# A change to a kernel

A Trainium2 kernel in raw Bass. Each change is traced through the code before it is run; then its result is given, and at the end why.

## The inputs

The reference program's inputs, by name, type and shape:

~~~text
x: float32 [12500, 64]
src: int32 [200000]
dst: int32 [200000]
edge_attr_64: float32 [200000, 64]
edge_type_8: int32 [200000]
edge_weight: float32 [200000]
node_type_4: int32 [12500]
L0_gnn_W1: float32 [64, 64]
L0_gnn_b1: float32 [64]
L0_gnn_W2: float32 [64, 64]
L0_gnn_b2: float32 [64]
L1_gnn_W1: float32 [64, 128]
L1_gnn_b1: float32 [128]
L1_gnn_W2: float32 [128, 64]
L1_gnn_b2: float32 [64]
L2_gnn_W0: float32 [64, 64]
L2_gnn_att0: float32 [1, 128]
L2_gnn_beta0: float32 [1]
L2_gnn_b0: float32 [64]
L2_gnn_W1: float32 [64, 64]
L2_gnn_att1: float32 [1, 128]
L2_gnn_beta1: float32 [1]
L2_gnn_b1: float32 [64]
L2_gnn_rW1: float32 [64, 64]
L2_gnn_rb1: float32 [64]
L2_gnn_rW2: float32 [64, 64]
L2_gnn_rb2: float32 [64]
L3_gnn_k_lin: float32 [4, 64, 64]
L3_gnn_q_lin: float32 [4, 64, 64]
L3_gnn_v_lin: float32 [4, 64, 64]
L3_gnn_a_lin: float32 [4, 64, 64]
L3_gnn_rel_att: float32 [8, 64, 64]
L3_gnn_rel_msg: float32 [8, 64, 64]
L3_gnn_rel_pri: float32 [8]
L3_gnn_skip: float32 [4]
~~~

## The kernel

This version passes the check below. Parts that the changes do not touch are left out, as marked.

~~~python
from contextlib import ExitStack
import concourse.bass as bass
from concourse import mybir
ALU = mybir.AluOpType
ACT = mybir.ActivationFunctionType
AX = mybir.AxisListType
F32 = mybir.dt.float32
BF16 = mybir.dt.bfloat16
I16 = mybir.dt.int16
I32 = mybir.dt.int32
U32 = mybir.dt.uint32
P = 128
C = 4
GE = P * C
N, E, F = 12500, 200000, 64
NT, NR = 4, 8
FULL = E // GE
STEPS = 8
GROUPS = -(-(FULL + 1) // STEPS) * STEPS
TAIL = E - GE
OVER = (FULL + 1) * GE - E
WIN = -(-N // P)
ND = -(-(N + P) // P) * P
OFF_IDLE = N
# ... lines 25 to 30 stand in the diff
CHUNKS = N // CH
BIG = 2.0 ** 99
LN_EPS = 1e-5
SM_EPS = 1e-16
COS_EPS2 = 1e-16
SLOPE = 0.2
def build(nc, io, out):
    with ExitStack() as ctx:
# ... lines 39 to 49 left out
            phase_sems.clear()
        def dram(name, shape, dt=F32):
            return nc.dram_tensor(name, shape, dt).ap()
        x1_d, x2_d, x3_d, h1_d, h2_d = (dram(f"{n}_d", (N, F)) for n in ("x1", "x2", "x3", "h1", "h2"))
        src_d = dram("src_d", (GROUPS + 1, P, C), I32)
        rel_d = dram("rel_d", (GROUPS + 1, P, C), I32)
# ... lines 56 to 62 stand in the diff
        stat_d = dram("stat_d", (ND, 3 * 4), BF16)
        stash_d = dram("stash_d", (GROUPS + 1, P, C * (F + 2)))
        reltab_d = dram("reltab_d", (NR * N, 2 * F))
        trash_d = dram("trash_d", (P, C * (F + 2)))
        acc = sb("acc", [P, ND])
        top = sb("top", [P, ND])
        iota16 = sb("iota16", [P, ND], I16)
        dstf = sb("dstf", [P, GROUPS * C + C])
        gate = sb("gate", [P, GROUPS * C + C])
        logit = sb("logit", [P, GROUPS * C + C])
        ecos = sb("ecos", [P, GROUPS * C + C])
        ident = sb("ident", [P, P])
        work = sb("work", [P, 5440])
        rows = [sb(f"rows{k}", [P, C, 2 * F]) for k in range(RING)]
        pay = [sb(f"pay{k}", [P, C, F + 1]) for k in range(RING)]
        dwin = [sb(f"dwin{k}", [P, 3 * (F + 2)], BF16) for k in range(RING)]
        idx = [sb(f"idx{k}", [P, C], I32) for k in range(RING)]
# ... lines 80 to 83 left out
        onehot = [work[:, k * 512:(k + 1) * 512].rearrange("p (c n) -> p c n", c=C) for k in range(RING)]
        turned = [work[:, 2048 + k * 256:2048 + (k + 1) * 256].bitcast(BF16) for k in range(RING)]
        block_ = [work[:, 3072 + k * 256:3072 + (k + 1) * 256].bitcast(BF16) for k in range(RING)]
# ... lines 87 to 103 left out
        def grouped(x):
            return x[0:FULL * GE].rearrange("(g p c) -> p g c", p=P, c=C)
        def tail(x):
            return x[TAIL:E].rearrange("(p c) -> p c", c=C)
        loaded, made, stored, sched = (sem(n) for n in ("loaded", "made", "prep_stored", "sched_stored"))
        acted, pooled, summed = sem("prep_acted"), sem("prep_pooled"), sem("steps_summed")
        cols = C * GROUPS
        raw_i = [top[:, k * 2048:k * 2048 + cols].bitcast(I32) for k in range(4)]
        raw_f = [acc[:, k * 2048:k * 2048 + cols] for k in range(6)]
        QP = GROUPS // 4
        spans = top[0:QP, 8192:8192 + 2048].bitcast(I32).rearrange("p (g e) -> p g e", g=4)
        spansf = acc[0:QP, 10240:10240 + 2048].rearrange("p (g e) -> p g e", g=4)
        lo, hi, nwin = small[0:QP, 0:4], small[0:QP, 4:8], small[0:QP, 8:12]
# ... lines 117 to 123 stand in the diff
        ones = small[:, 40:41]
        prod64 = work[0:64, 3072:3136]
        sg = wts[:, wcols["skip"][0]:wcols["beta"][1]]
        rel_made, windows_made, counts_made, total_made = (sem(n) for n in ("rel_made", "windows_made", "counts_made", "total_made"))
        with nc.Block() as block:
            loads = []
            @block.sync
            def _(sp):
                def load(dst, src):
                    loads.append(1)
                    sp.dma_start(dst, src).then_inc(loaded, 16)
                for k, name in enumerate(("dst", "src", "edge_weight", "edge_type_8")):
                    t = raw_i[k] if name != "edge_weight" else raw_f[5]
                    load(t[:, 0:C * FULL].rearrange("p (g c) -> p g c", c=C), grouped(io[name]))
                    for g in range(FULL, GROUPS):
                        load(t[:, C * g:C * g + C], tail(io[name]))
                full4 = FULL // 4
                load(spans[0:full4, :, :], io["dst"][0:full4 * 4 * GE].rearrange("(p g e) -> p g e", g=4, e=GE))
                for g in range(full4 * 4, GROUPS):
                    a = min(g * GE, TAIL)
                    load(spans[g // 4:g // 4 + 1, g % 4, :], io["dst"][a:a + GE].rearrange("(p e) -> p e", p=1))
                sp.wait_ge(pooled, 1)
                for name, key, k in (("W01", "L0_gnn_W1", 64), ("W02", "L0_gnn_W2", 64), ("W12", "L1_gnn_W2", 128),
                                     ("R1", "L2_gnn_rW1", 64), ("R2", "L2_gnn_rW2", 64)):
                    load(wt(name, k), io[key])
                load(wts[0:64, wcols["W11"][0]:wcols["W11"][1]], io["L1_gnn_W1"])
                load(wts[64:128, wcols["W11"][0]:wcols["W11"][1]], io["L1_gnn_W1"])
# ... lines 151 to 158 left out
                for t in range(NT):
                    a = wcols["skip"][0] + t // 2
                    load(wts[64 * (t % 2):64 * (t % 2) + 64, a:a + 1], io["L3_gnn_skip"][t:t + 1].partition_broadcast(64))
                for i, key in enumerate(("L2_gnn_beta0", "L2_gnn_beta1")):
                    a = wcols["beta"][0] + i
                    load(wts[:, a:a + 1], io[key].partition_broadcast(P))
                for name, key in (("b02", "L0_gnn_b2"), ("b12", "L1_gnn_b2"), ("bg0", "L2_gnn_b0"), ("bg1", "L2_gnn_b1"),
                                  ("rb2", "L2_gnn_rb2")):
                    load(bs(name), io[key].partition_broadcast(P))
                for name, key in (("att0", "L2_gnn_att0"), ("att1", "L2_gnn_att1")):
                    load(bs(name, 64), io[key].rearrange("a b -> (a b)").partition_broadcast(64))
                for name, key, k in (("b01", "L0_gnn_b1", 64), ("b11", "L1_gnn_b1", 128), ("rb1", "L2_gnn_rb1", 64)):
                    load(bs(name, k), io[key].rearrange("(a b) -> a b", b=1))
                sp.wait_ge(rel_made, 1)
                sp.dma_start(src_d[0:GROUPS].rearrange("g p c -> p g c"), raw_i[1].rearrange("p (g c) -> p g c", c=C)).then_inc(stored, 16)
                sp.dma_start(rel_d[0:GROUPS].rearrange("g p c -> p g c"), raw_i[2].rearrange("p (g c) -> p g c", c=C)).then_inc(stored, 16)
                sp.wait_ge(pooled, 2)
                sp.dma_start(iota_d.rearrange("(p a) b -> p (a b)", p=P), iota_i).then_inc(stored, 16)
                for d in (src_d, rel_d):
                    sp.dma_start(d[GROUPS], zero_i[:, 0:C]).then_inc(stored, 16)
                sp.dma_start(sched_d.rearrange("(p a) b -> p a b", p=P), idle).then_inc(stored, 16)
                sp.dma_start(dsttab_d[N:ND, :].rearrange("(p a) b -> p a b", p=(ND - N) // 2), dpad[0:(ND - N) // 2, :, :]).then_inc(stored, 16)
                sp.dma_start(stat_d[N:ND, :].rearrange("(p a) b -> p a b", p=(ND - N) // 2), dpad[0:(ND - N) // 2, :, 0:12]).then_inc(stored, 16)
                sp.wait_ge(windows_made, 1)
                sp.dma_start(base_d.rearrange("(p a) b -> p (a b)", p=QP), lo_i).then_inc(stored, 16)
                sp.dma_start(nwin_d.rearrange("(p a) b -> p (a b)", p=QP), hi_i).then_inc(stored, 16)
                sp.wait_ge(total_made, 1)
                sp.dma_start(iters_d, total_i).then_inc(stored, 16)
                sp.wait_ge(stored, 16 * 11)
# ... lines 188 to 195 stand in the diff
                nc.gpsimd.iota(iota16[:], pattern=[[1, ND]], base=0, channel_multiplier=0)
                nc.gpsimd.memset(ident[:], 0.0)
                nc.gpsimd.iota(iota_i, pattern=[[1, ND // P]], base=0, channel_multiplier=ND // P).then_inc(pooled, 1)
                pool.wait_ge(pooled, 2)
                nc.gpsimd.affine_select(out=ident[:], in_=ident[:], compare_op=ALU.not_equal, fill=1.0, base=0,
                                        pattern=[[-1, P]], channel_multiplier=1).then_inc(pooled, 1)
            @block.vector
            def _(dve):
                V = nc.vector
                add, mul = ALU.add, ALU.mult
# ... lines 206 to 210 left out
                def show(ins, signal):
                    ins.then_inc(signal, 1)
                    dve.wait_ge(signal, 1)
                dve.wait_ge(loaded, 16 * len(loads))
                dve.wait_ge(pooled, 3)
                link(V.tensor_copy(dstf[:, 0:cols], raw_i[0]))
                link(V.memset(dstf[0:OVER // C, C * FULL:C * FULL + C], -1.0))
                link(V.memset(dstf[:, C * (FULL + 1):], -1.0))
                link(V.tensor_copy(raw_f[1], raw_i[1]))
                link(V.tensor_copy(raw_f[2], raw_i[3]))
                link(V.scalar_tensor_tensor(raw_f[1], raw_f[2], float(N), raw_f[1], mul, add))
                show(V.tensor_copy(raw_i[2], raw_f[1]), rel_made)
                link(V.tensor_scalar(gate[:, 0:cols], raw_f[5], 4.0, -0.25, ALU.min, mul))
# ... lines 224 to 241 left out
                for i in range(2):
                    g, a = wcols[f"G{i}"][0], wcols[f"U{i}"][0]
                    att = bs(f"att{i}", 64)
                    for h in range(2):
                        link(V.tensor_tensor(prod64, wts[0:64, g:g + 64], att[:, 64 * h:64 * h + 64], mul))
                        link(V.tensor_reduce(wts[0:64, a + h:a + h + 1], prod64, AX.X, add))
# ... lines 248 to 250 left out
                link(V.tensor_tensor(ra, ra, wt("pri").unsqueeze(2).to_broadcast([64, NR, F]), mul))
                dve.wait_ge(acted, 1)
                link(V.tensor_scalar(sg, sg, 1.0, None, add))
                link(V.reciprocal(sg, sg))
                for i in range(2):
                    m, b = wcols["mix"][0] + 2 * i, wcols["beta"][0] + i
                    link(V.tensor_copy(wts[:, m + 1:m + 2], wts[:, b:b + 1]))
                    link(V.tensor_scalar(wts[:, m:m + 1], wts[:, b:b + 1], -1.0, 1.0, mul, add))
# ... lines 259 to 267 left out
                nc.scalar.activation(sg, sg, ACT.Exp, scale=-1.0).then_inc(acted, 1)
        with nc.Block() as block:
            @block.sync
            def _(sp):
                steps_n = sp.value_load(iters_d[0:1, 1:2], min_val=GROUPS, max_val=GROUPS * WIN)
# ... lines 273 to 281 stand in the diff
                    with sp.Fori(0, GROUPS) as g:
                        first = sp.value_load(base_d[bass.ds(g, 1), :], min_val=0, max_val=N - 1)
                        count = sp.value_load(nwin_d[bass.ds(g, 1), :], min_val=1, max_val=WIN)
                        with sp.Fori(0, count) as w:
# ... lines 286 to 296 stand in the diff
        def sweep(tag, kind, table=None, index_d=None):
            expand = kind in ("gat", "mix", "hgt")
            online = kind in ("gat", "hgt")
            R = {"sum": F, "sum_attr": 2 * F, "gat": 2, "mix": F + 1, "hgt": F + 1}[kind]
            width = {"sum": F, "sum_attr": F, "gat": F + 2, "mix": F + 2, "hgt": 2 * F}[kind]
            dw = 4 if kind == "mix" else F + 2
            L = dict(onehot=0, turned=0, turn_copied=0, blocked=0, expanded=0,
                     products=1, cos_summed=1, logit_summed=1, cos_scaled=1, leaky=1, cos_kept=1, masked=1, scored=1, spread=1,
                     max_found=2, max_hi=2, max_rest=2, max_mid=2, max_split=2, max_row=2, max_edge=2, fall=2, top_moved=2,
                     shifted=2, exped=2, relus=2, factors=2, paid=2, summed_=2, new_scaled=3, old_scaled=3, added=3)
            if kind in ("sum", "sum_attr"):
                L = dict(onehot=0, summed_=0, added=1)
            if kind == "mix":
                L = dict(onehot=0, turned=0, turn_copied=0, expanded=0, below=1, cos_part=1, gate_kept=1, shifted=1, exped=1,
                         gat_part=2, fused=2, weighed=2, gated=2, paid=3, summed_=3, added=4)
            S = {n: psem(f"{tag}_{n}") for n in L}
            s_idx = [psem(f"{tag}_idx{k}") for k in range(RING)]
            s_rows = [psem(f"{tag}_rows{k}") for k in range(RING)]
            s_dwin = [psem(f"{tag}_dwin{k}") for k in range(RING)] if expand else None
            s_attr = [psem(f"{tag}_attr{k}") for k in range(RING)] if kind == "sum_attr" else None
            s_stash = [psem(f"{tag}_stash{k}") for k in range(RING)] if kind == "gat" else None
            pool_cleared, dve_cleared = psem(f"{tag}_pool_cleared"), psem(f"{tag}_dve_cleared")
            last_rows = "scored" if kind == "gat" else "paid" if kind in ("mix", "hgt") else "summed_"
            by_target = stat_d if kind == "mix" else dsttab_d
            def rowv(k):
                if kind in ("sum", "sum_attr"):
                    return rows[k][:, :, 0:F]
                flat = rows[k][:].rearrange("p c f -> p (c f)")
                return flat[:, 0:C * width].rearrange("p (c f) -> p c f", c=C)
            turn_b, exp_b, sum_b = bank[0:2], bank[2:4], bank[6:8]
            spread_b, max_b = bank[4], bank[5]
            def w(eng, t, mine, name, ring=0):
                eng.wait_ge(S[name], t[0] + (t[1] - L[mine] + L[name] + 1 + PRIME - ring))
            def landed(eng, sem_, i, u, lag, per=16):
                eng.wait_ge(sem_, i * (per * (STEPS // RING)) + ((u - lag) // RING + 1) * per + 16)
            def prime(eng, *names):
# ... lines 333 to 365 stand in the diff
            @block.sync
            def _(sp):
                sp.wait_ge(pool_cleared, 1)
                sp.wait_ge(dve_cleared, 1)
                for k in range(RING):
                    if expand:
                        sp.dma_start(dwin[k][:, 0:3 * dw], by_target[0:P, :]).then_inc(s_dwin[k], 16)
                    if kind == "mix":
                        sp.dma_start(rowv(k), stash_d[k].rearrange("p (c f) -> p c f", c=C)).then_inc(s_rows[k], 16)
                    if kind == "gat":
                        sp.wait_ge(s_rows[k], 16)
                        sp.dma_start(stash_d[GROUPS].rearrange("p (c f) -> p c f", c=C), rowv(k)).then_inc(s_stash[k], 16)
                        sp.wait_ge(s_stash[k], 16)
                for k in range(RING):
                    if expand:
                        sp.wait_ge(s_dwin[k], 16)
                    if kind == "mix":
# ... lines 383 to 419 stand in the diff
                        sp.nop(nofuse=True)
            @block.gpsimd
            def _(pool):
                if online:
                    nc.gpsimd.memset(top[0:R, :], -BIG)
                if expand:
# ... lines 426 to 435 left out
                for k in range(RING):
                    nc.gpsimd.dma_start(rowv(k), table[0:P * C, :].rearrange("(p c) f -> p c f", c=C)).then_inc(s_rows[k], 16)
                n = rounds(pool)
                with pool.Fori(0, n) as i:
                    i4 = pool.snap(i * STEPS)
                    for u in range(STEPS):
                        k = u % RING
                        pool.wait_ge(s_idx[k], i * (16 * (STEPS // RING)) + (u // RING + 1) * 16)
                        pool.wait_ge(S[last_rows], i4 + (u + L[last_rows] + 1 + PRIME - RING))
                        if kind == "gat":
                            landed(pool, s_stash[k], i, u, 1)
                        landed(pool, s_rows[k], i, u, RING, 64)
                        pool.nop(nofuse=True)
                        for c in range(C):
                            nc.gpsimd.indirect_dma_start(
                                out=rowv(k)[:, c, :], out_offset=None, in_=table,
                                in_offset=bass.IndirectOffsetOnAxis(ap=idx[k][:, c:c + 1].bitcast(U32), axis=0)).then_inc(s_rows[k], 16)
# ... lines 453 to 455 left out
            def _(pe):
# ... lines 457 to 460 left out
                with pe.Fori(0, n) as i:
                    i4 = pe.snap(i * STEPS)
                    for u in range(STEPS):
# ... lines 464 to 472 left out
                        if online:
# ... lines 474 to 478 left out
                            pe.transpose(max_b[0:R, 0:P], src, ident[:]).then_inc(S["max_row"], 1)
# ... lines 480 to 495 left out
                        def sum_rows():
# ... lines 497 to 501 left out
                            if kind == "sum_attr":
                                pe.wait_ge(s_attr[k], i * (16 * (STEPS // RING)) + (u // RING + 1) * 16)
# ... lines 504 to 525 left out
            def _(act):
# ... lines 527 to 533 left out
                with act.Fori(0, n) as i:
                    i4 = act.snap(i * STEPS)
                    for u in range(STEPS):
# ... lines 537 to 540 left out
                        if online:
# ... lines 542 to 546 left out
                            if kind == "gat":
                                nc.scalar.activation(pay[k][:, :, 0], shift[k], ACT.Exp)
                                nc.scalar.activation(pay[k][:, :, 1], cosine[k], ACT.Exp).then_inc(S["exped"], 1)
                            else:
                                nc.scalar.activation(pay[k][:, :, F], shift[k], ACT.Exp).then_inc(S["exped"], 1)
                            w(act, t, "relus", "fall")
                            nc.scalar.activation(relu2[k % 2][0:R, 0:P], drop[k % 2][0:R, :], ACT.Relu, scale=-1.0)
                            nc.scalar.activation(relu2[k % 2][0:R, P:2 * P], drop[k % 2][0:R, :], ACT.Relu).then_inc(S["relus"], 1)
                            w(act, t, "factors", "relus")
                            w(act, t, "factors", "added", RING)
                            nc.scalar.activation(factor[k][0:R, :], relu2[k % 2][0:R, :], ACT.Exp, scale=-1.0).then_inc(S["factors"], 1)
                        else:
                            k = (u - 1) % RING
                            w(act, t, "exped", "shifted")
                            nc.scalar.activation(shift[k], shift[k], ACT.Exp).then_inc(S["exped"], 1)
# ... lines 562 to 564 left out
                            nc.scalar.activation(pay[k][:, :, F], score[k], ACT.Exp).then_inc(S["gated"], 1)
            @block.vector
            def _(dve):
                prime(dve, *[x for x in L if x not in ("turned", "expanded", "spread", "max_row", "max_edge", "summed_",
# ... lines 569 to 572 left out
                V.memset(acc[0:R, :], 0.0)
                if kind == "gat":
                    V.memset(logit[:], 0.0)
                    V.memset(ecos[:], 0.0)
                V.memset(work[:], 0.0).then_inc(dve_cleared, 1)
                dve.wait_ge(pool_cleared, 1)
# ... lines 579 to 593 stand in the diff
                            w(dve, t, "max_found", "spread")
                            w(dve, t, "max_found", "blocked")
                            w(dve, t, "max_found", "max_row", RING)
                            dve.nop(nofuse=True)
# ... lines 598 to 606 stand in the diff
                            signal(V.tensor_copy(gpart[k2][:, 0:1], gmax[k2][:, 0:1]), "max_hi")
                            ex = exp_b[k1 % 2][:, 0:C * dw].rearrange("p (c f) -> p c f", c=C)
                            w(dve, t, "products", "expanded")
                            rows_in(dve, i, u, 1)
                            signal(V.tensor_tensor(prod[:], rowv(k1)[:, :, 0:F], ex[:, :, 0:F], ALU.mult), "products")
                            w(dve, t, "max_rest", "max_hi")
                            signal(V.tensor_tensor(grest[:], gmax[k2][:, 0:1], gpart[k2][:, 0:1], ALU.subtract), "max_rest")
                            w(dve, t, "scored", "products")
                            w(dve, t, "scored", "exped", RING)
                            if kind == "hgt":
                                signal(V.tensor_reduce(score[k1], prod[:], AX.X, ALU.add), "scored")
                            else:
                                signal(V.tensor_reduce(cosine[k1], prod[:], AX.X, ALU.add), "cos_summed")
                                signal(V.tensor_tensor(score[k1], rowv(k1)[:, :, F], ex[:, :, F], ALU.add), "logit_summed")
                            w(dve, t, "max_mid", "max_rest")
                            signal(V.tensor_copy(gpart[k2][:, 1:2], grest[:]), "max_mid")
                            if kind == "gat":
                                w(dve, t, "leaky", "logit_summed")
                                signal(V.scalar_tensor_tensor(score[k1], score[k1], SLOPE, score[k1], ALU.mult, ALU.max), "leaky")
                                signal(V.tensor_tensor(cosine[k1], cosine[k1], rowv(k1)[:, :, F + 1], ALU.mult), "cos_scaled")
                            w(dve, t, "max_split", "max_mid")
                            signal(V.tensor_tensor(gpart[k2][:, 2:3], grest[:], gpart[k2][:, 1:2], ALU.subtract), "max_split")
                            if kind == "gat":
# ... lines 630 to 642 stand in the diff
                            signal(V.tensor_tensor(now, now, max_b[0:R, 0:P], ALU.max), "top_moved")
                        if kind == "mix":
# ... lines 645 to 653 stand in the diff
                            w(dve, t, "paid", "gated")
                            w(dve, t, "paid", "summed_", RING)
                            signal(V.tensor_tensor(pay[k3][:, :, 0:F], rowv(k3)[:, :, 0:F], pay[k3][:, :, F:F + 1].to_broadcast([P, C, F]),
                                                   ALU.mult), "paid")
                            exk = exp_b[k2 % 2][:, 0:C * dw].rearrange("p (c f) -> p c f", c=C)
                            w(dve, t, "gat_part", "exped")
                            w(dve, t, "gat_part", "gated", RING)
                            signal(V.tensor_tensor(score[k2], shift[k2], exk[:, :, 1], ALU.mult), "gat_part")
                            w(dve, t, "fused", "gat_part")
                            w(dve, t, "fused", "cos_part")
                            signal(V.tensor_tensor(score[k2], score[k2], ccol[k2], ALU.add), "fused")
                            w(dve, t, "weighed", "fused")
# ... lines 666 to 672 stand in the diff
                            signal(V.tensor_tensor(scaled[0:R, P:2 * P], total_, factor[k][0:R, 0:P], ALU.mult), "old_scaled")
                            w(dve, t, "new_scaled", "summed_")
                            signal(V.tensor_tensor(scaled[0:R, 0:P], sum_b[k % 2][0:R, 0:P], factor[k][0:R, P:2 * P], ALU.mult), "new_scaled")
                            if kind == "hgt":
                                w(dve, t, "paid", "exped")
                                w(dve, t, "paid", "summed_", RING)
                                signal(V.tensor_tensor(pay[k2][:, :, 0:F], rowv(k2)[:, :, F:2 * F], pay[k2][:, :, F:F + 1].to_broadcast([P, C, F]),
                                                       ALU.mult), "paid")
                            w(dve, t, "added", "new_scaled")
                            w(dve, t, "added", "old_scaled")
                            signal(V.tensor_tensor(total_, scaled[0:R, 0:P], scaled[0:R, P:2 * P], ALU.add), "added")
                        else:
# ... lines 685 to 691 stand in the diff
        gpart = [sb(f"gpart{k}", [P, 4], BF16) for k in range(RING)]
        grest = sb("grest", [P, 1])
        score = [small[:, 64 + 4 * k:68 + 4 * k] for k in range(RING)]
        cosine = [small[:, 96 + 4 * k:100 + 4 * k] for k in range(RING)]
        shift = [small[:, 128 + 4 * k:132 + 4 * k] for k in range(RING)]
        gcol = [small[:, 160 + 4 * k:164 + 4 * k] for k in range(RING)]
        ccol = [small[:, 192 + 4 * k:196 + 4 * k] for k in range(RING)]
# ... lines 699 to 710 left out
        def chunk(x, it):
            return x[bass.ds(it * CH, CH), :].rearrange("(p j) f -> p j f", j=J)
        def by_j(x, rows_, it):
            return x[0:rows_, bass.ds(it * CH, CH)].rearrange("r (p j) -> r j p", j=J)
        def area(k, at_, size):
            return work[0:k, at_:at_ + size]
# ... lines 717 to 730 left out
        def linker(dve, signal, it, per):
            count = [0]
            def link(ins):
                count[0] += 1
                ins.then_inc(signal, 1)
                dve.wait_ge(signal, it * per + count[0])
# ... lines 737 to 739 left out
        def layernorm(dve, link, y, S, it, out_t=None, stored_=None):
# ... lines 741 to 746 left out
            V.tensor_scalar(m2, m2, 1.0 / F, LN_EPS, ALU.mult, ALU.add).then_inc(S["var_ready"], 1)
# ... lines 748 to 751 left out
            V.tensor_tensor(y if out_t is None else out_t, y, wide(m2), ALU.mult).then_inc(S["y_ready"], 1)
# ... lines 753 to 756 left out
        def node_mlp(tag, x_in, x_out, w1, b1, w2, b2, k1, m1_, source, extra=None):
# ... lines 758 to 761 left out
            with nc.Block() as block:
                @block.sync
                def _(sp):
# ... lines 765 to 767 left out
                    def load(c):
                        sp.dma_start(x_t, chunk(x_in, c)).then_inc(S["x_in"], 16)
                        if extra is not None:
                            sp.dma_start(more_t, chunk(extra, c)).then_inc(S["x_in"], 16)
# ... lines 772 to 795 left out
                def _(pe):
# ... lines 797 to 802 left out
                    def hidden(c):
                        pe.wait_ge(S["h_ready"], c + 1)
                        pe.nop(nofuse=True)
                        pe.matmul(bank[1][0:m1_, 0:CH], wt(w1, k1), t_a[0:k1, :], start=True, stop=True).then_inc(S["hidden"], 1)
# ... lines 807 to 836 left out
                def _(dve):
                    V = nc.vector
                    def make_h(c):
                        if source == "sums":
                            V.tensor_copy(jp(t_a[0:k1, :]), by_j(acc, k1, c)).then_inc(S["h_ready"], 1)
                            return
                        dve.wait_ge(S["x_turned"], c + 1)
                        if source == "x_and_sums":
                            V.tensor_tensor(jp(t_a[0:F, :]), jp(bank[0][0:F, 0:CH]), by_j(acc, F, c), ALU.add).then_inc(S["h_ready"], 1)
                        else:
                            V.tensor_copy(t_a[0:F, :], bank[0][0:F, 0:CH]).then_inc(S["h_ready"], 1)
                    def finish(c):
                        link = linker(dve, S["link"], c, per)
                        dve.wait_ge(S["mlp_out"], c + 1)
                        V.tensor_tensor(y_t, jf(bank[2][0:Q, 0:256]), bs(b2, Q).unsqueeze(1).to_broadcast([Q, J, F]), ALU.add).then_inc(S["mlp_used"], 1)
# ... lines 852 to 855 left out
                        V.tensor_tensor(y_t, y_t, x_t, ALU.add).then_inc(S["x_used"], 1)
# ... lines 857 to 866 left out
        def ahead(eng, it, by=1):
# ... lines 868 to 873 left out
        def in_parts(dve, link, parts, x, last):
# ... lines 875 to 878 left out
            V.tensor_tensor(parts[:, :, 2, :], x, parts[:, :, 1, :], ALU.subtract).then_inc(last, 1)
# ... lines 880 to 883 left out
        def node_gat_tables(tag, x_in, layer):
# ... lines 885 to 887 left out
            with nc.Block() as block:
                @block.sync
                def _(sp):
                    def load_for_norm(c):
                        sp.dma_start(xh_t, chunk(x_in, c)).then_inc(S["x_for_norm"], 16)
                    def load(c):
                        sp.dma_start(x_t, chunk(x_in, c)).then_inc(S["x_in"], 16)
# ... lines 895 to 939 left out
                def _(dve):
                    V = nc.vector
                    def squares(c):
                        dve.wait_ge(S["x_for_norm"], c * 16 + 16)
                        V.tensor_tensor(sq_t, xh_t, xh_t, ALU.mult).then_inc(S["norm_link"], 1)
                        dve.wait_ge(S["norm_link"], c * 2 + 1)
                        V.tensor_reduce(m4, sq_t, AX.X, ALU.add).then_inc(S["norm_link"], 1)
# ... lines 947 to 968 left out
                    V.memset(work[0:Q, 2600:2600 + 528], 1.0).then_inc(S["rows_ready"], 1)
# ... lines 970 to 976 left out
        def node_stats(tag, layer):
# ... lines 978 to 981 left out
            with nc.Block() as block:
# ... lines 983 to 992 left out
                def _(act):
                    nc.scalar.activation(ecos[:], ecos[:], ACT.Exp).then_inc(S["cos_exped"], 1)
# ... lines 995 to 1004 left out
                def _(dve):
# ... lines 1006 to 1008 left out
                    with dve.Fori(0, CHUNKS) as it:
                        link = linker(dve, S["link"], it, per)
                        link(V.tensor_copy(jp(t_a[0:1, :]), by_j(top, 1, it)))
                        V.tensor_copy(jp(t_b[0:2, :]), by_j(acc, 2, it)).then_inc(S["rows_copied"], 1)
# ... lines 1013 to 1023 left out
        def node_gat_out(tag, layer, h_out, twice):
# ... lines 1025 to 1027 left out
            with nc.Block() as block:
# ... lines 1029 to 1051 left out
                def _(dve):
                    V = nc.vector
                    with dve.Fori(0, CHUNKS) as it:
                        link = linker(dve, S["link"], it, per)
                        V.tensor_copy(jp(t_a[0:F + 1, :]), by_j(acc, F + 1, it)).then_inc(S["h_ready"], 1)
# ... lines 1057 to 1085 left out
        def turn_typed(pe, signal):
# ... lines 1087 to 1090 left out
            mm.then_inc(signal, 1)
        types = io["node_type_4"].rearrange("(n j) -> n j", j=J)
        rel_t = top[0:Q, 0:NR * J * 2 * F].rearrange("p (r j f) -> p r j f", r=NR, j=J)
        def node_relations(tag, x_in):
# ... lines 1095 to 1098 left out
            with nc.Block() as block:
                @block.sync
                def _(sp):
                    def load(at_it):
                        sp.dma_start(x_t, chunk(x_in, at_it)).then_inc(S["x_in"], 16)
                        sp.dma_start(typ_i, types[bass.ds(at_it * Q, Q), :]).then_inc(S["x_in"], 16)
# ... lines 1105 to 1182 left out
        def node_last(tag, x_in):
# ... lines 1184 to 1187 left out
            with nc.Block() as block:
                @block.sync
                def _(sp):
                    def load(at_it):
                        sp.dma_start(x_t, chunk(x_in, at_it)).then_inc(S["x_in"], 16)
                        sp.dma_start(typ_i, types[bass.ds(at_it * Q, Q), :]).then_inc(S["x_in"], 16)
# ... lines 1194 to 1229 left out
                def _(dve):
                    V = nc.vector
                    with dve.Fori(0, CHUNKS) as it:
                        link = linker(dve, S["link"], it, per)
                        V.tensor_copy(jp(t_c[0:F + 1, :]), by_j(acc, F + 1, it)).then_inc(S["h_ready"], 1)
# ... lines 1235 to 1247 left out
                        V.tensor_tensor(y_t, jf(bank[3][0:Q, 0:256]), x_t, ALU.add).then_inc(S["x_used"], 1)
# ... lines 1249 to 1301 left out
~~~

## The check

Each version is built for the chip and then run in the instruction-level simulator with its race detector on. The run must end, and the outputs must be finite and agree with the reference within bounds. A version can fail by a data race, a semaphore race, a deadlock, NaN or inf, wrong values, a read of memory that it has not written, or a refusal by the build. The simulator fills memory that was never written with NaN and refuses most reads of bytes that still belong to an earlier tile.

## Change 1, to the kernel above

~~~diff
--- before.py
+++ after.py
@@ -25,6 +25,7 @@
 RING = 4
 LAG = 4
 ROUNDS = -(-(GROUPS * WIN + LAG + STEPS) // (STEPS * P)) * P
+HALVES = 2 * ROUNDS + P
 PRIME = 8
 Q, J = 125, 4
 CH = Q * J
@@ -56,7 +57,7 @@
         iota_d = dram("iota_d", (ND, 1), I32)
         base_d = dram("base_d", (GROUPS, 1), I32)
         nwin_d = dram("nwin_d", (GROUPS, 1), I32)
-        sched_d = dram("sched_d", (ROUNDS, 2 * STEPS), I32)
+        sched_d = dram("sched_d", (HALVES, 2 * RING), I32)
         iters_d = dram("iters_d", (1, 2), I32)
         srctab_d = dram("srctab_d", (N, F + 2))
         dsttab_d = dram("dsttab_d", (ND, 3 * (F + 2)), BF16)
@@ -117,7 +118,7 @@
         lo_i, hi_i = small[0:QP, 16:20].bitcast(I32), small[0:QP, 20:24].bitcast(I32)
         nsum = small[0:QP, 24:25]
         total, total_i = small[0:1, 32:34], small[0:1, 36:38].bitcast(I32)
-        idle = work[:, 0:ROUNDS // P * 2 * STEPS].bitcast(I32).rearrange("p (a b) -> p a b", b=2 * STEPS)
+        idle = work[:, 0:HALVES // P * 2 * RING].bitcast(I32).rearrange("p (a b) -> p a b", b=2 * RING)
         iota_i = work[:, 1024:1024 + ND // P].bitcast(I32)
         dpad = work[:, 1200:1200 + 3 * (F + 2)].bitcast(BF16).rearrange("p (a b) -> p a b", a=2)
         zero_i = work[:, 2048:2048 + C].bitcast(I32)
@@ -188,8 +189,8 @@
             @block.gpsimd
             def _(pool):
                 nc.gpsimd.memset(wts[:], 0.0).then_inc(pooled, 1)
-                nc.gpsimd.memset(idle[:, :, 0:STEPS], OFF_IDLE)
-                nc.gpsimd.memset(idle[:, :, STEPS:], GROUPS)
+                nc.gpsimd.memset(idle[:, :, 0:RING], OFF_IDLE)
+                nc.gpsimd.memset(idle[:, :, RING:], GROUPS)
                 nc.gpsimd.memset(zero_i, 0)
                 nc.gpsimd.memset(dpad, 0.0)
                 nc.gpsimd.memset(ones, 1.0)
@@ -273,9 +274,9 @@
                 at_reg, off_reg, place_reg = (sp.alloc_register(n) for n in ("step_at", "step_off", "step_place"))
                 cells = sched_d.rearrange("r (q b) -> (r q) b", b=1)
                 with sp.If(steps_n == GROUPS):
-                    sp.dma_start(sched_d[0:GROUPS // STEPS, 0:STEPS], base_d.rearrange("(r q) b -> r (q b)", q=STEPS)).then_inc(sched, 16)
-                    sp.dma_start(sched_d[0:GROUPS // STEPS, STEPS:2 * STEPS],
-                                 iota_d[0:GROUPS, :].rearrange("(r q) b -> r (q b)", q=STEPS)).then_inc(sched, 16)
+                    sp.dma_start(sched_d[0:GROUPS // RING, 0:RING], base_d.rearrange("(r q) b -> r (q b)", q=RING)).then_inc(sched, 16)
+                    sp.dma_start(sched_d[0:GROUPS // RING, RING:2 * RING],
+                                 iota_d[0:GROUPS, :].rearrange("(r q) b -> r (q b)", q=RING)).then_inc(sched, 16)
                     sp.wait_ge(sched, 32)
                 with sp.Else():
                     sp.reg_mov(at_reg, 0)
@@ -286,11 +287,11 @@
                             s = sp.snap(at_reg, min_val=0, max_val=GROUPS * WIN - 1)
                             sp.reg_mov(off_reg, first + w * P)
                             o = sp.snap(off_reg, min_val=0, max_val=N - 1)
-                            place = s * 2 - s % STEPS
+                            place = s * 2 - s % RING
                             sp.reg_mov(place_reg, place)
-                            place = sp.snap(place_reg, min_val=0, max_val=2 * STEPS * ROUNDS - STEPS - 1)
+                            place = sp.snap(place_reg, min_val=0, max_val=2 * RING * HALVES - RING - 1)
                             sp.dma_start(cells[bass.ds(place, 1), :], iota_d[bass.ds(o, 1), :]).then_inc(sched, 16)
-                            sp.dma_start(cells[bass.ds(place + STEPS, 1), :], iota_d[bass.ds(g, 1), :]).then_inc(sched, 16)
+                            sp.dma_start(cells[bass.ds(place + RING, 1), :], iota_d[bass.ds(g, 1), :]).then_inc(sched, 16)
                             sp.reg_add(at_reg, at_reg, 1)
                             sp.wait_ge(sched, (s + 1) * 32)
                             sp.nop(nofuse=True)
@@ -333,33 +334,22 @@
                 for n in names:
                     if n in S:
                         eng.sem_inc(S[n], PRIME)
-            def load_round(eng, i, lag_off, lag_grp):
-                regs, old_off, old_grp = carried[eng.engine.name]
-                eng.load(regs, sched_d[bass.ds(i, 1), :])
-                off = {u: eng.snap(regs[u], min_val=0, max_val=N) for u in range(STEPS)}
-                grp = {u: eng.snap(regs[STEPS + u], min_val=0, max_val=GROUPS) for u in range(STEPS)}
-                for b in range(1, lag_off + 1):
-                    off[-b] = eng.snap(old_off[b], min_val=0, max_val=N)
-                for b in range(1, lag_grp + 1):
-                    grp[-b] = eng.snap(old_grp[b], min_val=0, max_val=GROUPS)
-                return off, grp
-            def carry_round(eng, lag_off, lag_grp):
-                regs, old_off, old_grp = carried[eng.engine.name]
-                for b in range(1, lag_off + 1):
-                    eng.reg_mov(old_off[b], regs[STEPS - b])
-                for b in range(1, lag_grp + 1):
-                    eng.reg_mov(old_grp[b], regs[2 * STEPS - b])
-            def idle_before(eng, lag_off, lag_grp):
+            def start_schedule(eng):
                 if eng.engine.name not in carried:
-                    regs = [eng.alloc_register(f"round_{q}") for q in range(2 * STEPS)]
-                    old_off = [eng.alloc_register(f"old_off_{q}") for q in range(RING + 1)]
-                    old_grp = [eng.alloc_register(f"old_grp_{q}") for q in range(RING + 1)]
-                    carried[eng.engine.name] = regs, old_off, old_grp
-                _, old_off, old_grp = carried[eng.engine.name]
-                for b in range(1, lag_off + 1):
-                    eng.reg_mov(old_off[b], OFF_IDLE)
-                for b in range(1, lag_grp + 1):
-                    eng.reg_mov(old_grp[b], GROUPS)
+                    carried[eng.engine.name] = [[eng.alloc_register(f"{what}_{q}") for q in range(STEPS)] for what in ("window", "group")]
+                offs, grps = carried[eng.engine.name]
+                for q in range(RING, STEPS):
+                    eng.reg_mov(offs[q], OFF_IDLE)
+                    eng.reg_mov(grps[q], GROUPS)
+                load_half(eng, 0, 0)
+                return (lambda u: eng.snap(offs[u % STEPS], min_val=0, max_val=N),
+                        lambda u: eng.snap(grps[u % STEPS], min_val=0, max_val=GROUPS))
+            def load_half(eng, row, half):
+                offs, grps = carried[eng.engine.name]
+                eng.load(offs[half * RING:half * RING + RING] + grps[half * RING:half * RING + RING], sched_d[bass.ds(row, 1), :])
+            def load_behind(eng, i, u):
+                if u % RING == RING - 1:
+                    load_half(eng, i * 2 + (1 if u < RING else 2), 1 if u < RING else 0)
             block = ctx2.enter_context(nc.Block())
             def rounds(eng):
                 return eng.value_load(iters_d[0:1, 0:1], min_val=1, max_val=ROUNDS)
@@ -383,37 +373,35 @@
                         sp.wait_ge(s_rows[k], 16)
                 n = rounds(sp)
                 attr_reg = sp.alloc_register(f"{tag}_attr_at") if kind == "sum_attr" else None
-                lag_g = 3 if kind == "gat" else 0
-                idle_before(sp, 0, lag_g)
+                off, grp = start_schedule(sp)
                 with sp.Fori(0, n) as i:
-                    off, grp = load_round(sp, i, 0, lag_g)
                     i4 = sp.snap(i * STEPS)
                     for u in range(STEPS):
                         t, k = (i4, u), u % RING
                         sp.wait_ge(S[last_rows], i4 + (u + L[last_rows] + 1 + PRIME - RING))
                         sp.nop(nofuse=True)
                         if kind != "mix":
-                            sp.dma_start(idx[k][:], index_d[bass.ds(grp[u], 1), :, :].rearrange("g p c -> (g p) c")).then_inc(s_idx[k], 16)
+                            sp.dma_start(idx[k][:], index_d[bass.ds(grp(u), 1), :, :].rearrange("g p c -> (g p) c")).then_inc(s_idx[k], 16)
                         else:
-                            sp.dma_start(rowv(k), stash_d[bass.ds(grp[u], 1), :, :].rearrange("g p (c f) -> (g p) c f", c=C)).then_inc(s_rows[k], 16)
+                            sp.dma_start(rowv(k), stash_d[bass.ds(grp(u), 1), :, :].rearrange("g p (c f) -> (g p) c f", c=C)).then_inc(s_rows[k], 16)
                         if kind == "sum_attr":
-                            sp.reg_alu(attr_reg, grp[u] * GE, TAIL, ALU.min)
+                            sp.reg_alu(attr_reg, grp(u) * GE, TAIL, ALU.min)
                             e = sp.snap(attr_reg, min_val=0, max_val=TAIL)
                             sp.dma_start(rows[k][:, :, F:2 * F],
                                          io["edge_attr_64"][bass.ds(e, GE), :].rearrange("(p c) f -> p c f", c=C)).then_inc(s_attr[k], 16)
                         if expand:
                             w(sp, t, "expanded", "expanded", RING)
                             sp.nop(nofuse=True)
-                            sp.dma_start(dwin[k][:, 0:3 * dw], by_target[bass.ds(off[u], P), :]).then_inc(s_dwin[k], 16)
+                            sp.dma_start(dwin[k][:, 0:3 * dw], by_target[bass.ds(off(u), P), :]).then_inc(s_dwin[k], 16)
                         if kind == "gat":
                             j = (u - 3) % RING
                             landed(sp, s_rows[j], i, u, 3, 64)
                             sp.nop(nofuse=True)
                             landed(sp, s_stash[k], i, u, 1)
                             sp.nop(nofuse=True)
-                            sp.dma_start(stash_d[bass.ds(grp[u - 3], 1), :, :].rearrange("g p (c f) -> (g p) c f", c=C),
+                            sp.dma_start(stash_d[bass.ds(grp(u - 3), 1), :, :].rearrange("g p (c f) -> (g p) c f", c=C),
                                          rowv(j)).then_inc(s_stash[j], 16)
-                    carry_round(sp, 0, lag_g)
+                        load_behind(sp, i, u)
                 if kind == "gat":
                     for k in range(RING):
                         sp.wait_ge(s_stash[k], n * (16 * (STEPS // RING)) + 16)
@@ -579,15 +567,14 @@
                 dve.wait_ge(dve_cleared, 1)
                 n = rounds(dve)
                 back = L["added"]
-                gback = 1 if expand else 0
-                idle_before(dve, back, gback)
+                off, grp = start_schedule(dve)
                 with dve.Fori(0, n) as i:
-                    off, grp = load_round(dve, i, back, gback)
                     i4 = dve.snap(i * STEPS)
-                    col = {u: dve.snap(grp[u] * C) for u in grp}
                     for u in range(STEPS):
                         t, k = (i4, u), u % RING
                         k1, k2, k3 = (u - 1) % RING, (u - 2) % RING, (u - 3) % RING
+                        if expand:
+                            last_col = dve.snap(grp(u - 1) * C)
                         def signal(ins, name):
                             ins.then_inc(S[name], 1)
                         if online:
@@ -598,9 +585,11 @@
                             signal(V.tensor_tensor_reduce(out=block_[k2], in0=spread_b[:, :], in1=block_[k2], scale=1.0, scalar=-BIG,
                                                           op0=ALU.add, op1=ALU.max, accum_out=gmax[k2][:, 0:1]), "max_found")
                         w(dve, t, "onehot", "summed_", RING)
-                        signal(V.tensor_tensor(onehot[k], iota16[:, bass.ds(off[u], P)].unsqueeze(1).to_broadcast([P, C, P]),
-                                               dstf[:, bass.ds(col[u], C)].unsqueeze(2).to_broadcast([P, C, P]),
+                        signal(V.tensor_tensor(onehot[k], iota16[:, bass.ds(off(u), P)].unsqueeze(1).to_broadcast([P, C, P]),
+                                               dstf[:, bass.ds(grp(u) * C, C)].unsqueeze(2).to_broadcast([P, C, P]),
                                                ALU.is_equal), "onehot")
+                        if back < RING:
+                            load_behind(dve, i, u)
                         if online:
                             w(dve, t, "max_hi", "max_found")
                             w(dve, t, "max_hi", "max_edge", RING)
@@ -630,13 +619,13 @@
                                 w(dve, t, "masked", "leaky")
                                 signal(V.tensor_tensor(score[k1], score[k1], ex[:, :, F + 1], ALU.mult), "masked")
                                 w(dve, t, "cos_kept", "cos_scaled")
-                                signal(V.tensor_tensor(ecos[:, bass.ds(col[u - 1], C)], ecos[:, bass.ds(col[u - 1], C)], cosine[k1], ALU.add), "cos_kept")
+                                signal(V.tensor_tensor(ecos[:, bass.ds(last_col, C)], ecos[:, bass.ds(last_col, C)], cosine[k1], ALU.add), "cos_kept")
                                 w(dve, t, "scored", "masked")
-                                signal(V.tensor_tensor(logit[:, bass.ds(col[u - 1], C)], logit[:, bass.ds(col[u - 1], C)], score[k1], ALU.add), "scored")
+                                signal(V.tensor_tensor(logit[:, bass.ds(last_col, C)], logit[:, bass.ds(last_col, C)], score[k1], ALU.add), "scored")
                             w(dve, t, "shifted", "max_edge")
                             w(dve, t, "shifted", "exped", RING)
                             signal(V.tensor_tensor(shift[k2], score[k2], max_b[:, 128:128 + C], ALU.subtract), "shifted")
-                            now = top[0:R, bass.ds(off[u - 2], P)]
+                            now = top[0:R, bass.ds(off(u - 2), P)]
                             w(dve, t, "fall", "relus", 2)
                             w(dve, t, "fall", "top_moved", 1)
                             signal(V.tensor_tensor(drop[k2 % 2][0:R, :], now, max_b[0:R, 0:P], ALU.subtract), "fall")
@@ -645,9 +634,9 @@
                             ex = exp_b[k1 % 2][:, 0:C * dw].rearrange("p (c f) -> p c f", c=C)
                             w(dve, t, "below", "expanded")
                             w(dve, t, "below", "gat_part", RING)
-                            signal(V.tensor_tensor(shift[k1], logit[:, bass.ds(col[u - 1], C)], ex[:, :, 0], ALU.subtract), "below")
-                            signal(V.tensor_tensor(ccol[k1], ecos[:, bass.ds(col[u - 1], C)], ex[:, :, 2], ALU.mult), "cos_part")
-                            signal(V.tensor_copy(gcol[k1], gate[:, bass.ds(col[u - 1], C)]), "gate_kept")
+                            signal(V.tensor_tensor(shift[k1], logit[:, bass.ds(last_col, C)], ex[:, :, 0], ALU.subtract), "below")
+                            signal(V.tensor_tensor(ccol[k1], ecos[:, bass.ds(last_col, C)], ex[:, :, 2], ALU.mult), "cos_part")
+                            signal(V.tensor_copy(gcol[k1], gate[:, bass.ds(last_col, C)]), "gate_kept")
                             w(dve, t, "shifted", "below")
                             signal(V.tensor_tensor(shift[k1], shift[k1], ex[:, :, 3], ALU.mult), "shifted")
                             rows_in(dve, i, u, 3)
@@ -666,7 +655,7 @@
                             w(dve, t, "weighed", "gate_kept")
                             signal(V.tensor_tensor(score[k2], score[k2], gcol[k2], ALU.mult), "weighed")
                         k = (u - L["added"]) % RING
-                        total_ = acc[0:R, bass.ds(off[u - L["added"]], P)]
+                        total_ = acc[0:R, bass.ds(off(u - L["added"]), P)]
                         if online:
                             w(dve, t, "old_scaled", "factors")
                             w(dve, t, "old_scaled", "added", 1)
@@ -685,7 +674,8 @@
                             w(dve, t, "added", "summed_")
                             w(dve, t, "added", "added", 1)
                             signal(V.tensor_tensor(total_, total_, sum_b[k % 2][0:R, 0:P], ALU.add), "added")
-                    carry_round(dve, back, gback)
+                        if back >= RING:
+                            load_behind(dve, i, u)
         carried = {}
         warm = small[:, 240:241]
         gmax = [sb(f"gmax{k}", [P, 2]) for k in range(RING)]
~~~

### Trace

1. Hunks in order.
 - `HALVES` is added.
 - `sched_d` becomes (HALVES, 8).
 - `idle` is resized, and its two memsets split at RING.
 - The fast-path schedule copies use q=RING.
 - The slow path changes `place` and its bound.
 - `load_round`, `carry_round` and `idle_before` are replaced by `start_schedule`, `load_half` and `load_behind`.
 - The sync body calls `off(u)`, `grp(u)`, `grp(u - 3)` and ends each step with `load_behind`.
 - The vector body does the same for `iota16`, `dstf`, `ecos`, `logit`, `gate`, `top` and `acc` offsets. It adds `last_col` and two alternative places for `load_behind`.
 - No semaphore, PSUM bank or wait is touched.

2. Constants. FULL = 390 and GROUPS = 392. WIN = 98, so GROUPS*WIN = 38416. ROUNDS = ceil(38428/1024)*128 = 4864. HALVES = 9728 + 128 = 9856, which is 77*128. `idle` takes 77*8 = 616 columns of `work`, where it took 608. The next view, `iota_i`, begins at 1024, then `dpad` at 1200 and `zero_i` at 2048, so nothing overlaps. `sched_d.rearrange("(p a) b -> p a b", p=P)` is [128, 77, 8] and equals `idle`. Every row is therefore initialised by that store, and `sp.wait_ge(stored, 16 * 11)` still counts the same number of stores.

3. Does the schedule layout agree between writer and reader? With s = 4r+q, `place = s * 2 - s % RING` gives 8r+2q-q = 8r+q, and the group goes to 8r+q+4. Checks: s=0 gives 0 and 4; s=3 gives 3 and 7; s=4 gives 8 and 12; s=38415 gives 76827 and 76831. The declared maximum is 8*9856-5 = 78843; with +4 that is 78847, the last cell. The fast path writes rows 0..97 from 392 = 98*4 values, offsets in columns 0:4 and groups in 4:8. `load_half` takes four `offs` and then four `grps` from one row of 8. The orders match, and `sp.wait_ge(sched, 32)` still covers both copies.

4. Does the prefetch read a row out of bounds? The largest row is i*2+2 at i = n-1, thus 2n. With n at most 4864 that is 9728, below 9856; this is what the extra P rows are for. Row 2n holds idle values, or values that no further step consumes. `iters_d` and its computation are untouched. No engine writes `sched_d` during a sweep, so the additional reads meet no concurrent write.

5. Register contents over the trips. Before the loop, slots 4..7 hold OFF_IDLE and GROUPS, and slots 0..3 hold row 0 (steps 0..3). In trip 0, `load_behind` at u=3 puts row 1 into slots 4..7; at u=7 it puts row 2 into slots 0..3. A middle trip i enters with row 2i in the low half, loaded at u=7 as (i-1)*2+2, and row 2i-1 in the high half. The last trip is identical. A negative index works: (-1) % 8 = 7, (-4) % 8 = 4, which hold steps -1 and -4 of the preceding half, idle on trip 0 as the removed `idle_before` gave.

6. Sync engine: is something read after it is overwritten? All uses in a step precede `load_behind(sp, i, u)`. For gat, u=0,1,2 read `grp(u - 3)` in slots 5,6,7, still row 2i-1. At u=3 it reads slot 0, and only then is the high half replaced. At u=4,5,6 slots 1,2,3 are read while the low half is intact until the end of u=7. The index DMA at u=4 reads slot 4, loaded one step earlier.

7. Vector engine with an early load (`back < RING`). `back` is 1 for the sums and 3 for gat/hgt. At u=3 the load fills slots 4..7 after onehot. Later uses are `off(1)` and `off(0)` (online) or `off(2)` (sums), plus `last_col` from slot 2: all low. At u=7 the load fills slots 0..3, and later uses are slots 5, 4, 6: all high. At u=0, `off(-3)` is slot 5 and `off(-2)` slot 6, untouched since u=3 of the prior trip. No reader loses its value.

8. Vector engine for mix, `back` = 4. At u=3, `total_` needs `off(-1)`, slot 7. An early load would destroy it, but `if back >= RING:` puts the load after `added`. At u=7 it needs `off(3)`, slot 3, again read before the low half is replaced. At u=0 it needs slot 4, holding step -4.

9. Could `last_col` go stale? It is `dve.snap(grp(u - 1) * C)`, retaken each step. Even if evaluated late, its source slot is not in the half loaded in that step: at u=3 the source is 2, at u=7 it is 6. It is defined for `expand` kinds only; its readers are gat and mix, both in `expand`. The old `col` dictionary has no remaining printed use.

10. Is a repeated snap of a rewritten register valid? `off` and `grp` are lambdas that call `eng.snap` at each use, after the latest load. The passing sum_attr loop already rewrites `attr_reg` and snaps it again eight times per trip, so each snap reflects the current content. Instructions issued before a load carry operands from registers in sequencer order; the former top-of-loop load had the same relation to the u=7 instructions.

11. Bounds of dynamic slices: off up to 12500 plus 128 is 12628, within ND = 12672. grp*C up to 1568 plus 4 is 1572, the width of `dstf`, `gate`, `logit` and `ecos`. `bass.ds(grp(u) * C, C)` is an expression in an offset, like `bass.ds(it * CH, CH)` elsewhere.

12. Registers: persistent ones fall from 16+5+5 = 26 to 16 per engine. There are more snaps in the vector body for gat, mix and hgt, and a `load` now names two separate runs of four registers. The Trainium skill does not say how these are allocated or whether runs must adjoin; no printed line shows a refusal. Allocation is guarded by `carried`, so later sweeps reuse the registers and `start_schedule` resets both halves.

13. Neighbours of the added load: in the sync body it follows a DMA start, or the stash store; in the vector body it follows onehot or `added`. No wait is separated from the instruction it guards, and no increment is lost, so the PRIME and lag counts remain unchanged. The removed blocks contained no waits.

14. Weighing: layout, initialisation, row bound and lifetimes all close. The riskiest access is mix's `off(u - 4)` at u=3, closed by `if back >= RING:`; next is row 2n, closed by `HALVES = 2 * ROUNDS + P`. A residual risk lies in register handling by the builder. The forecast is that the version will pass.

Verdict before the run: it passes the check (chance of passing: 82 in 100).

### Result

The version passed the check.

## Why change 1 passed

A near version produced NaN or inf:

~~~text
NonfiniteError: dt.float32@small_set+128:[[256, 128], [1, 4]]_acted has 500 nonfinite elements, 97.65625%
~~~

From that version to this one (the hunks that bear on the fault; 3 others are left out):

~~~diff
--- before.py
+++ after.py
@@ -343,6 +343,6 @@
                     eng.reg_mov(grps[q], GROUPS)
                 load_half(eng, 0, 0)
-                return ({u: eng.snap(offs[u % STEPS], min_val=0, max_val=N) for u in range(-LAG, STEPS)},
-                        {u: eng.snap(grps[u % STEPS], min_val=0, max_val=GROUPS) for u in range(-LAG, STEPS)})
+                return (lambda u: eng.snap(offs[u % STEPS], min_val=0, max_val=N),
+                        lambda u: eng.snap(grps[u % STEPS], min_val=0, max_val=GROUPS))
             def load_half(eng, row, half):
                 offs, grps = carried[eng.engine.name]
@@ -574,5 +574,6 @@
                         t, k = (i4, u), u % RING
                         k1, k2, k3 = (u - 1) % RING, (u - 2) % RING, (u - 3) % RING
-                        col = {u: grp[u] * C, u - 1: grp[u - 1] * C}
+                        if expand:
+                            last_col = dve.snap(grp(u - 1) * C)
                         def signal(ins, name):
                             ins.then_inc(S[name], 1)
@@ -585,6 +586,6 @@
                                                           op0=ALU.add, op1=ALU.max, accum_out=gmax[k2][:, 0:1]), "max_found")
                         w(dve, t, "onehot", "summed_", RING)
-                        signal(V.tensor_tensor(onehot[k], iota16[:, bass.ds(off[u], P)].unsqueeze(1).to_broadcast([P, C, P]),
-                                               dstf[:, bass.ds(col[u], C)].unsqueeze(2).to_broadcast([P, C, P]),
+                        signal(V.tensor_tensor(onehot[k], iota16[:, bass.ds(off(u), P)].unsqueeze(1).to_broadcast([P, C, P]),
+                                               dstf[:, bass.ds(grp(u) * C, C)].unsqueeze(2).to_broadcast([P, C, P]),
                                                ALU.is_equal), "onehot")
                         if back < RING:
@@ -619,11 +620,11 @@
                                 signal(V.tensor_tensor(score[k1], score[k1], ex[:, :, F + 1], ALU.mult), "masked")
                                 w(dve, t, "cos_kept", "cos_scaled")
-                                signal(V.tensor_tensor(ecos[:, bass.ds(col[u - 1], C)], ecos[:, bass.ds(col[u - 1], C)], cosine[k1], ALU.add), "cos_kept")
+                                signal(V.tensor_tensor(ecos[:, bass.ds(last_col, C)], ecos[:, bass.ds(last_col, C)], cosine[k1], ALU.add), "cos_kept")
                                 w(dve, t, "scored", "masked")
-                                signal(V.tensor_tensor(logit[:, bass.ds(col[u - 1], C)], logit[:, bass.ds(col[u - 1], C)], score[k1], ALU.add), "scored")
+                                signal(V.tensor_tensor(logit[:, bass.ds(last_col, C)], logit[:, bass.ds(last_col, C)], score[k1], ALU.add), "scored")
                             w(dve, t, "shifted", "max_edge")
                             w(dve, t, "shifted", "exped", RING)
                             signal(V.tensor_tensor(shift[k2], score[k2], max_b[:, 128:128 + C], ALU.subtract), "shifted")
-                            now = top[0:R, bass.ds(off[u - 2], P)]
+                            now = top[0:R, bass.ds(off(u - 2), P)]
                             w(dve, t, "fall", "relus", 2)
                             w(dve, t, "fall", "top_moved", 1)
@@ -634,7 +635,7 @@
                             w(dve, t, "below", "expanded")
                             w(dve, t, "below", "gat_part", RING)
-                            signal(V.tensor_tensor(shift[k1], logit[:, bass.ds(col[u - 1], C)], ex[:, :, 0], ALU.subtract), "below")
-                            signal(V.tensor_tensor(ccol[k1], ecos[:, bass.ds(col[u - 1], C)], ex[:, :, 2], ALU.mult), "cos_part")
-                            signal(V.tensor_copy(gcol[k1], gate[:, bass.ds(col[u - 1], C)]), "gate_kept")
+                            signal(V.tensor_tensor(shift[k1], logit[:, bass.ds(last_col, C)], ex[:, :, 0], ALU.subtract), "below")
+                            signal(V.tensor_tensor(ccol[k1], ecos[:, bass.ds(last_col, C)], ex[:, :, 2], ALU.mult), "cos_part")
+                            signal(V.tensor_copy(gcol[k1], gate[:, bass.ds(last_col, C)]), "gate_kept")
                             w(dve, t, "shifted", "below")
                             signal(V.tensor_tensor(shift[k1], shift[k1], ex[:, :, 3], ALU.mult), "shifted")
@@ -655,5 +656,5 @@
                             signal(V.tensor_tensor(score[k2], score[k2], gcol[k2], ALU.mult), "weighed")
                         k = (u - L["added"]) % RING
-                        total_ = acc[0:R, bass.ds(off[u - L["added"]], P)]
+                        total_ = acc[0:R, bass.ds(off(u - L["added"]), P)]
                         if online:
                             w(dve, t, "old_scaled", "factors")
~~~

The easiest break is a register that is rewritten inside the loop while its value is taken outside it. `load_half` now refills `offs` and `grps` in the middle of each trip, so every use has to take its value after the load that last filled its slot. The line that does this is `lambda u: eng.snap(offs[u % STEPS], min_val=0, max_val=N)` with its twin for `grps`: each call snaps again at the point of use.

The near version snapped once, in a dict built before `Fori`. Its values stayed at row 0 for steps 0 to 3 and at `OFF_IDLE`/`GROUPS` for the rest. Every trip, at least 392/8 = 49 of them, then repeated the first four steps. In the gat sweep `logit` is added to on each visit, while `top` keeps only the largest value of a single visit, so repeated positive scores can pile up well above the maximum.

The message names offset 128 of the small tile with 4 columns, which matches `shift[0]`, and 500 of 512 elements, 97.65625%. An overflowing Exp of `shift` in the mix sweep is likely; the message does not name the instruction.

The rule comes from the code and this run: a snapped value does not follow later writes to its register.

The half-row lifetimes also hold: `if back >= RING:` delays mix's load past `off(u - L["added"])`.

On a chip. No chip run of this version is shown, and a pass in the simulator leaves that open.

The trace in hindsight. The forecast was right. Step 10 decided it: the lambdas snap at each use, after the latest load, as the passing code does with `attr_reg`. Steps 5 to 8 close the other real risk, slot lifetimes, including mix's slots 7 and 3 at u=3 and u=7. The recount agrees: ROUNDS 4864, HALVES 9856, 616 columns of `idle`, last cell 78847, largest row 9728. Step 12 left register allocation and the two-run `load` as a doubt; the pass settles both for the build and simulator. Step 4's bound on n rests on the printed limits in `rounds`, since the computation of `iters_d` is left out.

To carry over. When a change moves a register load into the middle of an unrolled loop body, check that each use takes a snap made after the load that last filled that register, and that every older value kept in the same half is read before the load that replaces it.
